# Three-layer compressed interaction network with a dense top MLP

A Trainium2 kernel in raw Bass, and a series of changes to it. Each change is traced through the code, then its result is given.

Sixteen streams of 64 samples pass through three layers as the 48 phases of `ORDER`, with two streams interleaved in slots `s = stream % 2`. Pool gathers embeddings into `emb`; sync stores them to `scratch` and loads them back as `base` and `rolled`. The vector engine and Pool multiply `rolled` by the slot's `xk_ps` or `xk_sb` into the rings `zd` and `zg`, and the tensor engine accumulates the weighted products in `acc`. The scalar engine's `evacuate` writes the ReLU of `acc` as the next layer's operand and into `relu_ab`, which `reduce_d` sums into `zpart` for an MLP run once per pair of streams. Every engine follows its own program, and hand-placed semaphore counts give the only order between engines.

## The inputs

The reference program's inputs, by name, type and shape:

~~~text
dense_ctx: float32 [1024, 16]
ids: int32 [1024, 32]
tbl_0: float32 [1250, 16]
tbl_1: float32 [1000, 16]
tbl_2: float32 [1000, 16]
tbl_3: float32 [1000, 16]
tbl_4: float32 [125000, 16]
tbl_5: float32 [1250, 16]
tbl_6: float32 [12500, 16]
tbl_7: float32 [1000, 16]
tbl_8: float32 [1000, 16]
tbl_9: float32 [12500, 16]
tbl_10: float32 [1000, 16]
tbl_11: float32 [12500, 16]
tbl_12: float32 [12500, 16]
tbl_13: float32 [12500, 16]
tbl_14: float32 [1000, 16]
tbl_15: float32 [1250, 16]
tbl_16: float32 [1000, 16]
tbl_17: float32 [125000, 16]
tbl_18: float32 [1250, 16]
tbl_19: float32 [1000, 16]
tbl_20: float32 [12500, 16]
tbl_21: float32 [12500, 16]
tbl_22: float32 [12500, 16]
tbl_23: float32 [1250, 16]
tbl_24: float32 [125000, 16]
tbl_25: float32 [1000, 16]
tbl_26: float32 [125000, 16]
tbl_27: float32 [1000, 16]
tbl_28: float32 [12500, 16]
tbl_29: float32 [125000, 16]
tbl_30: float32 [1250, 16]
tbl_31: float32 [1000, 16]
W_top1: float32 [208, 512]
b_top1: float32 [512]
W_top2: float32 [512, 256]
b_top2: float32 [256]
W_top3: float32 [256, 1]
L0_rec_W0: float32 [32, 32, 64]
L0_rec_W1: float32 [32, 64, 64]
L0_rec_W2: float32 [32, 64, 64]
~~~

## The kernel

This version passes the check below.

~~~python
from contextlib import ExitStack
import numpy as np
import concourse.bass as bass
from concourse import mybir
F32 = mybir.dt.float32
I32 = mybir.dt.int32
U32 = mybir.dt.uint32
ALU = mybir.AluOpType
ACT = mybir.ActivationFunctionType
AX_X = mybir.AxisListType.X
P = 128
FIELDS = 32
DIM = 16
BATCH = 1024
MAPS = 64
SAMPLES = 64
COLS = SAMPLES * DIM
HALF = 512
SH = SAMPLES // 2
STREAMS = BATCH // SAMPLES
TB = 2 * SAMPLES
TILES = BATCH // TB
GROUPS = P // FIELDS
GATHERS = SAMPLES // GROUPS
ROWS = 2 * FIELDS
NCH = FIELDS * MAPS // P
BASES = [1, 5, 9, 13, 0, 2, 3, 4, 6, 7, 8, 10, 11, 12, 14, 15]
L0CH = 4
H1, H2 = 512, 256
DENSE = 16
ZD_ROWS = MAPS + DENSE
Y_ROW = 96
ZD_BUFS = 3
ZG_BUFS = 4
DMA_RING = 8192
ORDER = [(0, 0), (0, 1), (1, 0), (0, 2), (1, 1)]
for _t in range(1, TILES):
    ORDER += [(2 * _t, 0), (2 * _t - 1, 2), (2 * _t, 1), (2 * _t + 1, 0), (2 * _t, 2), (2 * _t + 1, 1)]
ORDER += [(STREAMS - 1, 2)]
HEAD = 5
POOL_CHUNKS = {(0, 0): 0, (1, 0): 0, (0, 1): 4, (1, 1): 2, (0, 2): 4, (1, 2): 2}
POOL_CHUNKS_FIRST = {(0, 0): 0, (1, 0): 0, (0, 1): 0, (1, 1): 2, (0, 2): 0, (1, 2): 2}
SUMS_AFTER = [5, 5, 4]
GATHERS_FIRST = 51
GATHERS_BEFORE = 5
GATHERS_AFTER = {1: [4, 5], 2: [1, 1, 1, 5], 4: [3, 1, 1, 1], 5: [2, 2]}
class Plan:
    def __init__(self):
        self.dve, self.pool, self.merged = [], [], []
        nd = ng = 0
        for stream, layer in ORDER:
            n = L0CH if layer == 0 else NCH
            split = n - (POOL_CHUNKS if stream > 1 else POOL_CHUNKS_FIRST)[stream % 2, layer]
            dve = [("dve", nd + i, j, min(2, split - j)) for i, j in enumerate(range(0, split, 2))]
            pool = [("pool", ng + i, j, 1) for i, j in enumerate(range(split, n))]
            merged, taken = [], 0
            for i, item in enumerate(dve):
                merged.append(item)
                while taken < len(pool) and (taken + 1) * len(dve) <= (i + 1) * (len(pool) + 1):
                    merged.append(pool[taken])
                    taken += 1
            self.dve.append(dve)
            self.pool.append(pool)
            self.merged.append(merged + pool[taken:])
            nd += len(dve)
            ng += len(pool)
PLAN = Plan()
def phase_of(stream, layer):
    return ORDER.index((stream, layer))
def before_in_slot(q):
    same = [x for x in range(q) if ORDER[x][0] % 2 == ORDER[q][0] % 2]
    return same[-1] if same else None
def sums_at():
    items = [(q, x) for q in range(len(ORDER)) for x in range(len(PLAN.dve[q]))]
    at = []
    for q, (_, layer) in enumerate(ORDER):
        i = items.index((q, len(PLAN.dve[q]) - 1)) + SUMS_AFTER[layer]
        at.append(items[i] if i < len(items) else None)
    return at
def evacuations(q):
    return sum(layer < 2 for _, layer in ORDER[:q + 1])
def build_cin_tower(nc, ids, dense_t, tables, w0a, w0b, w12, wtop1, btop1, wtop2, btop2, wtop3, eye, out):
    with ExitStack() as ctx:
        def sb(name, shape, dt=F32):
            return ctx.enter_context(nc.sbuf_tensor(name, shape, dt))
        def psum(name, shape):
            return ctx.enter_context(nc.psum_tensor(name, shape, F32))
        def sem(name):
            return ctx.enter_context(nc.semaphore(name))
        rolled = sb("rolled", [P, 2, NCH, COLS])
        zd = sb("zd", [P, ZD_BUFS, 2, COLS])
        zg = sb("zg", [P, ZG_BUFS, COLS])
        xk_sb = sb("xk_sb", [P, 2, COLS])
        base = sb("base", [P, COLS])
        relu_ab = sb("relu_ab", [P, 2, HALF])
        emb = sb("emb", [P, 2, GATHERS * DIM])
        ids_sb = sb("ids_sb", [P, 1 + STREAMS * GATHERS], I32)
        index = sb("index", [P, STREAMS * GATHERS], I32)
        w0 = sb("w0", [P, L0CH + 1, MAPS])
        w12_sb = sb("w12_sb", [P, 2, NCH, MAPS])
        wt1a = sb("wt1a", [P, H1])
        wt1b = sb("wt1b", [ZD_ROWS, H1])
        wt2 = sb("wt2", [P, H1 // P, H2])
        wt3 = sb("wt3", [P, H2 // P])
        bt1 = sb("bt1", [P, H1 // P])
        bt2 = sb("bt2", [P, H2 // P])
        eye_sb = sb("eye_sb", [P, P])
        zpart = sb("zpart", [P, 2, 3, 2, SH])
        z01 = sb("z01", [P, TB])
        z2d_y = sb("z2d_y", [P, BATCH])
        h1 = sb("h1", [P, H1 // P, TB])
        h2 = sb("h2", [P, H2 // P, TB])
        z2d, y_sb = z2d_y[0:ZD_ROWS, :], z2d_y[Y_ROW:Y_ROW + 1, :]
        w0rev = zg[:, 0, 0:L0CH * MAPS].rearrange("p (j k) -> p j k", k=MAPS)
        acc = psum("acc", [P, 2, HALF])
        xk_ps = psum("xk_ps", [P, 2, COLS])
        stage = psum("stage", [P, HALF])
        mlp = psum("mlp", [P, HALF])
        scratch = nc.dram_tensor("x0_scratch", [STREAMS, ROWS, COLS], F32, kind="Internal").ap()
        first_ids_in = sem("first_ids_in")
        later_ids_in = sem("later_ids_in")
        first_index = sem("first_index")
        later_index = sem("later_index")
        w0_in = sem("w0_in")
        w0_ready = sem("w0_ready")
        const_in = sem("const_in")
        const_count = 16 * 10
        gathered = [sem("gathered_a"), sem("gathered_b")]
        scratch_in = [sem("scratch_a_in"), sem("scratch_b_in")]
        base_in = sem("base_in")
        rolled_in = [[sem(f"rolled_{'ab'[s]}{j}_in") for j in range(NCH)] for s in range(2)]
        base_ps = sem("base_ps")
        squares_ready = sem("squares_ready")
        zd_ready = sem("zd_ready")
        zd_used = sem("zd_used")
        zg_ready = sem("zg_ready")
        zg_used = sem("zg_used")
        xk_ps_ready = sem("xk_ps_ready")
        xk_sb_ready = sem("xk_sb_ready")
        relu_ready = sem("relu_ready")
        reduced = sem("reduced")
        zsum_done = sem("zsum_done")
        zsum_sb = sem("zsum_sb")
        h1_done = sem("h1_done")
        h1_sb = sem("h1_sb")
        h2_done = sem("h2_done")
        h2_sb = sem("h2_sb")
        y_done = sem("y_done")
        y_ready = sem("y_ready")
        last_z01_done = sem("last_z01_done")
        last_z01_sb = sem("last_z01_sb")
        last_z2_done = sem("last_z2_done")
        last_z2_sb = sem("last_z2_sb")
        last_h1_done = sem("last_h1_done")
        last_h1_sb = sem("last_h1_sb")
        last_h2_done = sem("last_h2_done")
        last_h2_sb = sem("last_h2_sb")
        out_done = sem("out_done")
        block = ctx.enter_context(nc.Block())
        def repeated(x, w):
            return bass.AP(x.tensor, x.offset, [x.ap[0], [0, w], x.ap[-1]])
        def by_half(x):
            return x.rearrange("p (s h b) -> p s h b", s=2, h=2)
        last_h1_bank = [xk_ps[:, 0, 0:TB], xk_ps[:, 0, HALF:HALF + TB], stage[:, 0:TB], acc[:, 0, 0:TB]]
        last_h2_bank = [mlp[:, 0:TB], acc[:, 1, 0:TB]]
        last_y_bank = xk_ps[0:1, 0, 0:TB]
        @block.sync
        def _(sp):
            def store_scratch(i):
                sp.wait_ge(gathered[i % 2], 16 * GATHERS * (i // 2 + 1))
                for copy in range(2):
                    sp.dma_start(scratch[i, copy * FIELDS:(copy + 1) * FIELDS, :].rearrange(
                        "f (g c) -> (f g) c", g=GROUPS), emb[:, i % 2, :]).then_inc(scratch_in[i % 2], 16)
            def rows_from(first, i, step):
                return bass.AP(scratch.tensor, scratch.offset + (i * ROWS + first) * COLS,
                               [[COLS, FIELDS], [step * COLS, GROUPS], [1, COLS]])
            def load_stream(i):
                s = i % 2
                sp.wait_ge(scratch_in[s], 32 * (i // 2 + 1))
                if i > 0:
                    sp.wait_ge(base_ps, 2 * i)
                    sp.wait_ge(squares_ready, i)
                sp.dma_start(base[:, :], rows_from(0, i, 0)).then_inc(base_in, 16)
                order = PLAN.merged[phase_of(i - 2, 2) if i > 1 else phase_of(i, 1)]
                for who, n, first, w in order:
                    if i > 1:
                        sp.wait_ge(zd_ready if who == "dve" else zg_ready, n + 1)
                    for j in range(first, first + w):
                        sp.dma_start(rolled[:, s, j, :], rows_from(BASES[j], i, 1)).then_inc(rolled_in[s][j], 16)
            sp.dma_start(ids_sb[:, 0:1 + GATHERS], ids[:, 0:1 + GATHERS]).then_inc(first_ids_in, 16)
            sp.dma_start(ids_sb[:, 1 + GATHERS:], ids[:, 1 + GATHERS:]).then_inc(later_ids_in, 16)
            sp.dma_start(w0[:, :, :], w0a).then_inc(w0_in, 16)
            sp.dma_start(w0rev, w0b).then_inc(w0_in, 16)
            sp.dma_start(w12_sb[:, 0, :, :], w12[0]).then_inc(const_in, 16)
            sp.dma_start(w12_sb[:, 1, :, :], w12[1]).then_inc(const_in, 16)
            sp.dma_start(eye_sb[:, :], eye).then_inc(const_in, 16)
            sp.dma_start(wt1a[:, :], wtop1[0:P, :]).then_inc(const_in, 16)
            sp.dma_start(wt1b[:, :], wtop1[P:P + ZD_ROWS, :]).then_inc(const_in, 16)
            sp.dma_start(wt2[:, :, :], wtop2.rearrange("(c p) n -> p c n", p=P)).then_inc(const_in, 16)
            sp.dma_start(wt3[:, :], wtop3).then_inc(const_in, 16)
            sp.dma_start(bt1[:, :], btop1).then_inc(const_in, 16)
            sp.dma_start(bt2[:, :], btop2).then_inc(const_in, 16)
            sp.dma_start(z2d[MAPS:ZD_ROWS, :], dense_t).then_inc(const_in, 16)
            for i in range(STREAMS):
                store_scratch(i)
                load_stream(i)
            sp.wait_ge(y_ready, TILES)
            sp.dma_start(out.rearrange("b o -> o b"), y_sb[:, :]).then_inc(out_done, 16)
            sp.wait_ge(out_done, 16)
        @block.gpsimd
        def _(pool):
            def gather(g):
                i, c = g // GATHERS, g % GATHERS
                if c == 0:
                    if i == 1:
                        pool.wait_ge(later_index, 1)
                    if i > 1:
                        pool.wait_ge(scratch_in[i % 2], 32 * (i // 2))
                pool.indirect_dma_start(emb[:, i % 2, c * DIM:(c + 1) * DIM], None, tables,
                                        bass.IndirectOffsetOnAxis(index[:, g:g + 1].bitcast(U32), 0)
                                        ).then_inc(gathered[i % 2], 16)
            def product(q, n, j):
                stream, layer = ORDER[q]
                s = stream % 2
                if n >= ZG_BUFS:
                    pool.wait_ge(zg_used, n - ZG_BUFS + 1)
                if layer == 1:
                    pool.wait_ge(rolled_in[s][j], 16 * (stream // 2 + 1))
                nc.gpsimd.tensor_tensor(zg[:, n % ZG_BUFS, :], rolled[:, s, j, :], xk_sb[:, s, :],
                                        ALU.mult).then_inc(zg_ready, 1)
            total = STREAMS * GATHERS
            pool.wait_ge(first_index, 1)
            done = 0
            def gathers(n):
                nonlocal done
                for g in range(done, min(total, done + n)):
                    gather(g)
                    done = g + 1
            gathers(GATHERS_FIRST)
            for q in range(len(ORDER)):
                k = (q - HEAD) % 6
                if q >= HEAD and k == 0:
                    gathers(GATHERS_BEFORE)
                if PLAN.pool[q]:
                    pool.wait_ge(xk_sb_ready, 4 * evacuations(before_in_slot(q)))
                for x, (_, n, j, _) in enumerate(PLAN.pool[q]):
                    product(q, n, j)
                    if k in GATHERS_AFTER:
                        gathers(GATHERS_AFTER[k][x])
        @block.vector
        def _(dve):
            dve.wait_ge(first_ids_in, 16)
            nc.vector.tensor_tensor(index[:, 0:GATHERS], ids_sb[:, 1:1 + GATHERS],
                                    ids_sb[:, 0:1].to_broadcast([P, GATHERS]), ALU.add).then_inc(first_index, 1)
            dve.wait_ge(later_ids_in, 16)
            nc.vector.tensor_tensor(index[:, GATHERS:], ids_sb[:, 1 + GATHERS:],
                                    ids_sb[:, 0:1].to_broadcast([P, (STREAMS - 1) * GATHERS]),
                                    ALU.add).then_inc(later_index, 1)
            dve.wait_ge(w0_in, 32)
            nc.vector.tensor_tensor(w0[:, 0:L0CH, :], w0[:, 0:L0CH, :], w0rev,
                                    ALU.add).then_inc(w0_ready, 1)
            def reduce_d(q):
                stream, layer = ORDER[q]
                s, t = stream % 2, stream // 2
                if layer == 0 and s == 0 and t > 1:
                    dve.wait_ge(zsum_done, t - 1)
                dve.wait_ge(relu_ready, q + 1)
                nc.vector.tensor_reduce(zpart[:, t % 2, layer, s, :],
                                        relu_ab[:, s, :].rearrange("p (b d) -> p b d", d=DIM),
                                        AX_X, ALU.add).then_inc(reduced, 1)
            sums = sums_at()
            for q, (stream, layer) in enumerate(ORDER):
                s = stream % 2
                if layer == 0:
                    dve.wait_ge(base_ps, 2 * (stream + 1))
                else:
                    dve.wait_ge(xk_ps_ready, 4 * evacuations(before_in_slot(q)))
                for x, (_, n, j, w) in enumerate(PLAN.dve[q]):
                    if n >= ZD_BUFS:
                        dve.wait_ge(zd_used, n - ZD_BUFS + 1)
                    for c in range(j, j + w):
                        if layer == 0 or (layer == 1 and c >= L0CH):
                            dve.wait_ge(rolled_in[s][c], 16 * (stream // 2 + 1))
                    nc.vector.tensor_tensor(zd[:, n % ZD_BUFS, 0:w, :], rolled[:, s, j:j + w, :],
                                            repeated(xk_ps[:, s, :], w), ALU.mult).then_inc(zd_ready, 1)
                    for r in range(q):
                        if sums[r] == (q, x):
                            reduce_d(r)
            for r in range(len(ORDER)):
                if sums[r] is None:
                    reduce_d(r)
        @block.scalar
        def _(act):
            def base_to_ps(i):
                s = i % 2
                act.wait_ge(base_in, 16 * (i + 1))
                for h in range(2):
                    nc.scalar.copy(xk_ps[:, s, h * HALF:(h + 1) * HALF],
                                   base[:, h * HALF:(h + 1) * HALF]).then_inc(base_ps, 1)
                nc.scalar.activation(xk_sb[:, s, :], base[:, :], ACT.Square).then_inc(squares_ready, 1)
            def evacuate(q):
                stream, layer = ORDER[q]
                s = stream % 2
                who, n, _, _ = PLAN.merged[q][-1]
                act.wait_ge(zd_used if who == "dve" else zg_used, n + 1)
                if layer < 2:
                    for dst, ready in ((xk_ps, xk_ps_ready), (xk_sb, xk_sb_ready)):
                        for h in range(2):
                            for copy in range(2):
                                nc.scalar.activation(
                                    dst[copy * MAPS:(copy + 1) * MAPS, s, h * HALF:(h + 1) * HALF],
                                    acc[h * MAPS:(h + 1) * MAPS, s, :], ACT.Relu).then_inc(ready, 1)
                before = before_in_slot(q)
                if before is not None:
                    act.wait_ge(reduced, before + 1)
                nc.scalar.activation(relu_ab[:, s, :], acc[:, s, :], ACT.Relu).then_inc(relu_ready, 1)
            def zsum_to_sb(m):
                act.wait_ge(zsum_done, m + 1)
                nc.scalar.copy(z01[:, :], mlp[:, 0:TB]).then_inc(zsum_sb, 1)
                nc.scalar.copy(z2d[0:MAPS, m * TB:(m + 1) * TB], mlp[0:MAPS, TB:2 * TB]).then_inc(zsum_sb, 1)
            def h1_to_sb(m):
                act.wait_ge(h1_done, m + 1)
                for c in range(H1 // P):
                    nc.scalar.activation(h1[:, c, :], mlp[:, c * TB:(c + 1) * TB], ACT.Relu,
                                         bias=bt1[:, c:c + 1]).then_inc(h1_sb, 1)
            def h2_to_sb(m):
                act.wait_ge(h2_done, m + 1)
                for c in range(H2 // P):
                    nc.scalar.activation(h2[:, c, :], mlp[:, c * TB:(c + 1) * TB], ACT.Relu,
                                         bias=bt2[:, c:c + 1]).then_inc(h2_sb, 1)
            def y_to_sb(m):
                act.wait_ge(y_done, m + 1)
                nc.scalar.copy(y_sb[:, m * TB:(m + 1) * TB], mlp[0:1, 0:TB]).then_inc(y_ready, 1)
            base_to_ps(0)
            evacuate(0)
            base_to_ps(1)
            for q in range(1, len(ORDER)):
                stream, layer = ORDER[q]
                k = (q - HEAD) % 6 if q >= HEAD else None
                m = (q - HEAD) // 6
                if q == HEAD:
                    act.wait_ge(const_in, const_count)
                if q < len(ORDER) - 1:
                    if k == 2:
                        zsum_to_sb(m)
                    if k == 4:
                        h1_to_sb(m)
                    if k == 5:
                        h2_to_sb(m)
                evacuate(q)
                if k == 5:
                    y_to_sb(m)
                if layer == 2 and stream + 2 < STREAMS:
                    base_to_ps(stream + 2)
            act.wait_ge(last_z01_done, 1)
            nc.scalar.copy(z01[:, :], stage[:, 0:TB]).then_inc(last_z01_sb, 1)
            m = TILES - 1
            act.wait_ge(last_z2_done, 1)
            nc.scalar.copy(z2d[0:MAPS, m * TB:], mlp[0:MAPS, TB:2 * TB]).then_inc(last_z2_sb, 1)
            for c in range(H1 // P):
                act.wait_ge(last_h1_done, c + 1)
                nc.scalar.activation(h1[:, c, :], last_h1_bank[c], ACT.Relu, bias=bt1[:, c:c + 1]
                                     ).then_inc(last_h1_sb, 1)
            for c in range(H2 // P):
                act.wait_ge(last_h2_done, c + 1)
                nc.scalar.activation(h2[:, c, :], last_h2_bank[c], ACT.Relu, bias=bt2[:, c:c + 1]
                                     ).then_inc(last_h2_sb, 1)
            act.wait_ge(y_done, TILES)
            nc.scalar.copy(y_sb[:, m * TB:], last_y_bank).then_inc(y_ready, 1)
        @block.tensor
        def _(pe):
            def phase(q, between=None):
                stream, layer = ORDER[q]
                s = stream % 2
                merged = PLAN.merged[q]
                before = before_in_slot(q)
                if before is not None:
                    pe.wait_ge(relu_ready, before + 1)
                for i, (who, n, j, w) in enumerate(merged):
                    pe.wait_ge(zd_ready if who == "dve" else zg_ready, n + 1)
                    for c in range(w):
                        weights = w0[:, j + c, :] if layer == 0 else w12_sb[:, layer - 1, j + c, :]
                        z = zd[:, n % ZD_BUFS, c, :] if who == "dve" else zg[:, n % ZG_BUFS, :]
                        for h in range(2):
                            end = nc.tensor.matmul(acc[h * MAPS:(h + 1) * MAPS, s, :], weights,
                                                   z[:, h * HALF:(h + 1) * HALF],
                                                   start=(i == 0 and c == 0),
                                                   stop=(i == len(merged) - 1 and c == w - 1))
                    end.then_inc(zd_used if who == "dve" else zg_used, 1)
                    if layer == 0 and i == 0:
                        pe.wait_ge(squares_ready, stream + 1)
                        for h in range(2):
                            nc.tensor.matmul(acc[h * MAPS:(h + 1) * MAPS, s, :], w0[:, L0CH, :],
                                             xk_sb[:, s, h * HALF:(h + 1) * HALF], start=False, stop=False)
                    if between is not None and i == len(merged) * 2 // 3:
                        between()
            def half_sums(m, dst, layer):
                for h in range(2):
                    end = nc.tensor.matmul(by_half(dst)[:, :, h, :], eye_sb[:, h * MAPS:(h + 1) * MAPS],
                                           zpart[:, m % 2, layer, :, :], start=True, stop=True)
                return end
            def zsum(m):
                pe.wait_ge(reduced, phase_of(2 * m + 1, 2) + 1)
                if m > 0:
                    pe.wait_ge(y_ready, m)
                half_sums(m, mlp[0:MAPS, 0:TB], 0)
                half_sums(m, mlp[MAPS:P, 0:TB], 1)
                half_sums(m, mlp[0:MAPS, TB:2 * TB], 2).then_inc(zsum_done, 1)
            def mlp1(m):
                pe.wait_ge(zsum_sb, 2 * (m + 1))
                for c in range(H1 // P):
                    dst = mlp[:, c * TB:(c + 1) * TB]
                    nc.tensor.matmul(dst, wt1a[:, c * P:(c + 1) * P], z01[:, :], start=True, stop=False)
                    end = nc.tensor.matmul(dst, wt1b[:, c * P:(c + 1) * P], z2d[:, m * TB:(m + 1) * TB],
                                           start=False, stop=True)
                end.then_inc(h1_done, 1)
            def mlp2(m):
                pe.wait_ge(h1_sb, 4 * (m + 1))
                for c in range(H2 // P):
                    for k in range(H1 // P):
                        end = nc.tensor.matmul(mlp[:, c * TB:(c + 1) * TB], wt2[:, k, c * P:(c + 1) * P],
                                               h1[:, k, :], start=(k == 0), stop=(k == H1 // P - 1))
                end.then_inc(h2_done, 1)
            def mlp3(m):
                pe.wait_ge(h2_sb, 2 * (m + 1))
                for k in range(H2 // P):
                    end = nc.tensor.matmul(mlp[0:1, 0:TB], wt3[:, k:k + 1], h2[:, k, :],
                                           start=(k == 0), stop=(k == H2 // P - 1))
                end.then_inc(y_done, 1)
            pe.wait_ge(w0_ready, 1)
            pe.wait_ge(const_in, const_count)
            def last_sums():
                pe.wait_ge(reduced, phase_of(STREAMS - 1, 1) + 1)
                half_sums(TILES - 1, stage[0:MAPS, 0:TB], 0)
                half_sums(TILES - 1, stage[MAPS:P, 0:TB], 1).then_inc(last_z01_done, 1)
            for q in range(HEAD):
                phase(q)
            for m in range(TILES - 1):
                q = HEAD + 6 * m
                phase(q)
                phase(q + 1)
                phase(q + 2, lambda: zsum(m))
                phase(q + 3)
                phase(q + 4, lambda: mlp1(m))
                phase(q + 5, lambda: mlp2(m))
                mlp3(m)
            phase(len(ORDER) - 1, last_sums)
            m = TILES - 1
            pe.wait_ge(last_z01_sb, 1)
            pe.wait_ge(relu_ready, len(ORDER) - 1)
            for c in range(H1 // P):
                nc.tensor.matmul(last_h1_bank[c], wt1a[:, c * P:(c + 1) * P], z01[:, :], start=True, stop=False)
            pe.wait_ge(y_ready, m)
            pe.wait_ge(reduced, len(ORDER))
            half_sums(m, mlp[0:MAPS, TB:2 * TB], 2).then_inc(last_z2_done, 1)
            pe.wait_ge(last_z2_sb, 1)
            for c in range(H1 // P):
                nc.tensor.matmul(last_h1_bank[c], wt1b[:, c * P:(c + 1) * P], z2d[:, m * TB:],
                                 start=False, stop=True).then_inc(last_h1_done, 1)
            for k in range(H1 // P):
                pe.wait_ge(last_h1_sb, k + 1)
                for c in range(H2 // P):
                    end = nc.tensor.matmul(last_h2_bank[c], wt2[:, k, c * P:(c + 1) * P], h1[:, k, :],
                                           start=(k == 0), stop=(k == H1 // P - 1))
                    if k == H1 // P - 1:
                        end.then_inc(last_h2_done, 1)
            for k in range(H2 // P):
                pe.wait_ge(last_h2_sb, k + 1)
                end = nc.tensor.matmul(last_y_bank, wt3[:, k:k + 1], h2[:, k, :],
                                       start=(k == 0), stop=(k == H2 // P - 1))
            end.then_inc(y_done, 1)
def layout(inputs):
    p = np.arange(P)
    base = np.array(BASES)
    m = (base[:, None] + p[None, :] % 4 + p[None, :] // 4) % FIELDS
    h = np.broadcast_to(p % MAPS, m.shape)
    w12 = np.stack([np.asarray(inputs[f"L0_rec_W{n}"])[m, h].transpose(1, 0, 2) for n in (1, 2)])
    W0 = np.asarray(inputs["L0_rec_W0"])
    h0 = np.broadcast_to(p // 4, m.shape)
    w0a = np.zeros((P, L0CH + 1, MAPS), np.float32)
    w0a[:, 0:L0CH] = W0[m, h0].transpose(1, 0, 2)[:, 0:L0CH]
    w0a[0:P:4, L0CH] = W0[np.arange(FIELDS), np.arange(FIELDS)]
    w0b = np.array(W0[h0, m].transpose(1, 0, 2)[:, 0:L0CH])
    w0b[3:P:4, L0CH - 1] = 0.0
    tables = [np.asarray(inputs[f"tbl_{f}"]) for f in range(FIELDS)]
    first = np.concatenate([[0], np.cumsum([len(x) for x in tables])[:-1]]).astype(np.int32)
    ids = np.asarray(inputs["ids"]).reshape(STREAMS, GROUPS, GATHERS, FIELDS).transpose(3, 1, 0, 2)
    ids = np.concatenate([np.repeat(first, GROUPS)[:, None], ids.reshape(P, STREAMS * GATHERS)], axis=1)
    return {
        "ids": ids.astype(np.int32),
        "dense_t": np.asarray(inputs["dense_ctx"]).T,
        "tables": np.concatenate(tables),
        "w0a": w0a, "w0b": w0b, "w12": w12,
        "wtop1": np.asarray(inputs["W_top1"]), "btop1": np.asarray(inputs["b_top1"]).reshape(-1, P).T,
        "wtop2": np.asarray(inputs["W_top2"]), "btop2": np.asarray(inputs["b_top2"]).reshape(-1, P).T,
        "wtop3": np.asarray(inputs["W_top3"]).reshape(-1, P).T,
        "eye": np.eye(P, dtype=np.float32),
    }
def kernel(**inputs):
    from concourse import bacc
    from concourse.bass_utils import run_bass_kernel_spmd
    arrays = {f"{k}_in": np.ascontiguousarray(v) for k, v in layout(inputs).items()}
    nc = bacc.Bacc("TRN2", target_bir_lowering=False, num_devices=1,
                   dynamic_dma_scratch_size=DMA_RING)
    aps = {k[:-3]: nc.dram_tensor(k, v.shape, mybir.dt.from_np(v.dtype), kind="ExternalInput").ap()
           for k, v in arrays.items()}
    out = nc.dram_tensor("y_out", (BATCH, 1), F32, kind="ExternalOutput").ap()
    build_cin_tower(nc, out=out, **aps)
    r = run_bass_kernel_spmd(nc, [arrays], core_ids=[0])
    return r.results[0]["y_out"]
~~~

## The check

Each version is built for the chip and then run in the instruction-level simulator with its race detector on. The run must end, and the outputs must be finite and agree with the reference within bounds. A version can fail by a data race (a PSUM bank conflict among them), a semaphore race, a deadlock, NaN or inf, wrong values, a read of memory that it has not written, or a refusal by the build. The simulator fills memory that was never written with NaN and refuses most reads of bytes that still belong to an earlier tile.

## Change 1, to the kernel above

~~~diff
--- before.py
+++ after.py
@@ -268,27 +268,29 @@
                 nc.vector.tensor_reduce(zpart[:, t % 2, layer, s, :],
                                         relu_ab[:, s, :].rearrange("p (b d) -> p b d", d=DIM),
                                         AX_X, ALU.add).then_inc(reduced, 1)
-            sums = sums_at()
-            for q, (stream, layer) in enumerate(ORDER):
-                s = stream % 2
-                if layer == 0:
-                    dve.wait_ge(base_ps, 2 * (stream + 1))
-                else:
-                    dve.wait_ge(xk_ps_ready, 4 * evacuations(before_in_slot(q)))
-                for x, (_, n, j, w) in enumerate(PLAN.dve[q]):
-                    if n >= ZD_BUFS:
-                        dve.wait_ge(zd_used, n - ZD_BUFS + 1)
-                    for c in range(j, j + w):
-                        if layer == 0 or (layer == 1 and c >= L0CH):
-                            dve.wait_ge(rolled_in[s][c], 16 * (stream // 2 + 1))
-                    nc.vector.tensor_tensor(zd[:, n % ZD_BUFS, 0:w, :], rolled[:, s, j:j + w, :],
-                                            repeated(xk_ps[:, s, :], w), ALU.mult).then_inc(zd_ready, 1)
-                    for r in range(q):
-                        if sums[r] == (q, x):
-                            reduce_d(r)
-            for r in range(len(ORDER)):
-                if sums[r] is None:
-                    reduce_d(r)
+            sums_first = {(1, 3): 0, (3, 1): 1, (3, 4): 2, (4, 4): 3, (5, 4): 4}
+            sums_after = {(1, 1): -1, (2, 2): 0, (2, 5): 1, (3, 4): 2, (4, 4): 3, (5, 4): 4}
+            for t in range(TILES):
+                for k in range(6):
+                    q = 6 * t + k
+                    stream, layer = ORDER[q]
+                    s = stream % 2
+                    if layer == 0:
+                        dve.wait_ge(base_ps, 2 * (stream + 1))
+                    else:
+                        dve.wait_ge(xk_ps_ready, 4 * evacuations(before_in_slot(q)))
+                    for x, (_, n, j, w) in enumerate(PLAN.dve[q]):
+                        if n >= ZD_BUFS:
+                            dve.wait_ge(zd_used, n - ZD_BUFS + 1)
+                        for c in range(j, j + w):
+                            if layer == 0 or (layer == 1 and c >= L0CH):
+                                dve.wait_ge(rolled_in[s][c], 16 * (stream // 2 + 1))
+                        nc.vector.tensor_tensor(zd[:, n % ZD_BUFS, 0:w, :], rolled[:, s, j:j + w, :],
+                                                repeated(xk_ps[:, s, :], w), ALU.mult).then_inc(zd_ready, 1)
+                        which = (sums_first if t == 0 else sums_after).get((k, x))
+                        if which is not None:
+                            reduce_d(6 * t + which)
+            reduce_d(6 * TILES - 1)
         @block.scalar
         def _(act):
             def base_to_ps(i):
@@ -334,26 +336,34 @@
             base_to_ps(0)
             evacuate(0)
             base_to_ps(1)
-            for q in range(1, len(ORDER)):
-                stream, layer = ORDER[q]
-                k = (q - HEAD) % 6 if q >= HEAD else None
-                m = (q - HEAD) // 6
-                if q == HEAD:
-                    act.wait_ge(const_in, const_count)
-                if q < len(ORDER) - 1:
-                    if k == 2:
-                        zsum_to_sb(m)
-                    if k == 4:
-                        h1_to_sb(m)
-                    if k == 5:
-                        h2_to_sb(m)
+            evacuate(1)
+            evacuate(2)
+            evacuate(3)
+            base_to_ps(2)
+            evacuate(4)
+            evacuate(5)
+            base_to_ps(3)
+            act.wait_ge(const_in, const_count)
+            for t in range(1, TILES):
+                last = t == TILES - 1
+                q = 6 * t
                 evacuate(q)
-                if k == 5:
-                    y_to_sb(m)
-                if layer == 2 and stream + 2 < STREAMS:
-                    base_to_ps(stream + 2)
-            act.wait_ge(last_z01_done, 1)
-            nc.scalar.copy(z01[:, :], stage[:, 0:TB]).then_inc(last_z01_sb, 1)
+                evacuate(q + 1)
+                zsum_to_sb(t - 1)
+                evacuate(q + 2)
+                h1_to_sb(t - 1)
+                evacuate(q + 3)
+                h2_to_sb(t - 1)
+                evacuate(q + 4)
+                if not last:
+                    base_to_ps(2 * t + 2)
+                y_to_sb(t - 1)
+                if last:
+                    act.wait_ge(last_z01_done, 1)
+                    nc.scalar.copy(z01[:, :], stage[:, 0:TB]).then_inc(last_z01_sb, 1)
+                evacuate(q + 5)
+                if not last:
+                    base_to_ps(2 * t + 3)
             m = TILES - 1
             act.wait_ge(last_z2_done, 1)
             nc.scalar.copy(z2d[0:MAPS, m * TB:], mlp[0:MAPS, TB:2 * TB]).then_inc(last_z2_sb, 1)
~~~

The change rewrites the vector and scalar loops in rounds of six phases, placing every `reduce_d` but the last from a fixed table and spelling out the order of `evacuate` and `base_to_ps`. Two things are to be checked: whether every `(k, x)` key names an item that `PLAN.dve` contains, so each phase is reduced, and whether `base_to_ps(3)` writes `xk_ps` and `xk_sb` only after stream 1's last products.

Phase 5 is `(2, 0)`, whose four chunks make two vector items, so `x` is 0 or 1 there. The key `(5, 4)` of `sums_first` matches nothing and `reduce_d(4)` is never called. In later rounds `(2, 2)` and `(2, 5)` name layer-0 phases of two items as well. Reductions are missing, but the first scalar wait they touch is in `evacuate(6)`, for `reduced` at 5.

Before `evacuate(6)` the scalar engine runs `evacuate(5)` and then `base_to_ps(3)`. That call copies `base` into `xk_ps[:, 1, ...]` after waiting only for `base_in` at 64. Phase 6 is `(1, 2)`, and its seven vector items, numbers 29 to 35, read `repeated(xk_ps[:, s, :], w)` in the same slot. The scalar engine's latest news of the vector engine is `evacuate(5)`'s wait for `zd_used` at 29, which covers items through 28. Sync's load of `base` waits for `scratch_in`, `base_ps` and `squares_ready`, and none of these follows phase 6's vector items.

The copy and those reads are therefore unordered on one PSUM bank. The Trainium skill's page on PSUM calls this a collision for any two engines in one bank and quadrant.

Verdict: it fails with a data race.

Result: the version failed with a data race.

~~~text
PsumBankConflict: PSUM bank conflict (core 0): Activation WRITE(xk_ps) and the earlier DVE READ(xk_ps) both use PSUM bank 4, partitions 0-31, and nothing orders them: the earlier instruction is DVE instruction #43 and engine Activation is only synchronized with DVE instructions through #36. Two engines may not access one 2048-byte PSUM bank within the same 32-partition quadrant at the same time, reads included and whether or not their bytes overlap (here partitions 0-127 on DVE and 0-127 on Activation): the bank is one single-ported RAM per partition and the hardware does not arbitrate. On trn2 the NEFF runs to completion and NRT reports TRAINIUM_NC_ERROR_TYPE_PSUM_COLLISION (NRT_EXEC_COMPLETED_WITH_ERR, code 1004), a colliding read can return corrupted data and a colliding Activation or DVE write is mostly dropped; measured for every pairing of a PE write, an Activation read or write and a DVE read or write in one block, clean across quadrants and across banks. Order the two with a semaphore wait, or put them on different banks. (neuron-cc's scheduler fences such pairs, in a pass concourse does not run; Tile serializes the accesses to each PSUM bank.)
[cut]
~~~

## Change 2, to the kernel above

~~~diff
--- before.py
+++ after.py
@@ -429,29 +429,31 @@
                 end.then_inc(y_done, 1)
             pe.wait_ge(w0_ready, 1)
             pe.wait_ge(const_in, const_count)
-            def last_sums():
-                pe.wait_ge(reduced, phase_of(STREAMS - 1, 1) + 1)
-                half_sums(TILES - 1, stage[0:MAPS, 0:TB], 0)
-                half_sums(TILES - 1, stage[MAPS:P, 0:TB], 1).then_inc(last_z01_done, 1)
-            for q in range(HEAD):
+            for q in range(6):
                 phase(q)
-            for m in range(TILES - 1):
-                q = HEAD + 6 * m
+            for t in range(1, TILES):
+                q = 6 * t
                 phase(q)
                 phase(q + 1)
-                phase(q + 2, lambda: zsum(m))
+                zsum(t - 1)
+                phase(q + 2)
+                mlp1(t - 1)
                 phase(q + 3)
-                phase(q + 4, lambda: mlp1(m))
-                phase(q + 5, lambda: mlp2(m))
-                mlp3(m)
-            phase(len(ORDER) - 1, last_sums)
+                mlp2(t - 1)
+                phase(q + 4)
+                mlp3(t - 1)
+                if t == TILES - 1:
+                    pe.wait_ge(reduced, q + 4)
+                    half_sums(t, stage[0:MAPS, 0:TB], 0)
+                    half_sums(t, stage[MAPS:P, 0:TB], 1).then_inc(last_z01_done, 1)
+                phase(q + 5)
             m = TILES - 1
             pe.wait_ge(last_z01_sb, 1)
-            pe.wait_ge(relu_ready, len(ORDER) - 1)
+            pe.wait_ge(relu_ready, 6 * m + 5)
             for c in range(H1 // P):
                 nc.tensor.matmul(last_h1_bank[c], wt1a[:, c * P:(c + 1) * P], z01[:, :], start=True, stop=False)
             pe.wait_ge(y_ready, m)
-            pe.wait_ge(reduced, len(ORDER))
+            pe.wait_ge(reduced, 6 * TILES)
             half_sums(m, mlp[0:MAPS, TB:2 * TB], 2).then_inc(last_z2_done, 1)
             pe.wait_ge(last_z2_sb, 1)
             for c in range(H1 // P):
~~~

The change regroups the tensor engine's phases in rounds of six and runs `zsum`, `mlp1`, `mlp2` and the last partial sums between phases rather than inside them. Two things are to be checked: whether each of these steps still runs before any phase that needs the evacuation queued behind it, and whether `reduced` at `q + 4` covers every `zpart` entry that the sums into `stage` read.

On the scalar engine `zsum_to_sb` stands before `evacuate(7)`, `h1_to_sb` before `evacuate(9)`, `h2_to_sb` before `evacuate(10)`, and `y_to_sb` before `evacuate(11)`. The tensor engine needs these evacuations in phases 9, 10, 12 and 12, through its own waits or the vector engine's `reduce_d` waits. It now issues `zsum(0)` after phase 7, `mlp1(0)` after 8, `mlp2(0)` after 9 and `mlp3(0)` after 10. Each step comes before the phase that needs it, and rounds repeat this by six, so nothing blocks.

In the last round `q` is 42, so `pe.wait_ge(reduced, q + 4)` asks for 46 and covers phases 0 to 45. The sums into `stage` read `zpart[:, 1, 1, :, :]`, whose stream 15 part comes from phase 46, `(15, 1)`. `reduce_d(46)` follows vector item `x` of 4 in phase 47, and that item waits for `zd_used` to count item 1 of phase 47. Phase 47's matmuls are issued after these sums, and the Trainium skill's TensorE page states that matmuls complete in program order.

The read therefore always precedes the write, with no race. It takes stream 11's layer-1 sums from tile 5, and samples 960 to 1023 get wrong outputs.

Verdict: it gives wrong values.

Result: the version gave wrong values.

~~~text
output 0 (1024, 1): relative error 3.657e-02 (under 2e-2 is asked for); farthest at (973, 0): 17.794187545776367 for 10.02242660522461
~~~

## Change 3, to the kernel above

~~~diff
--- before.py
+++ after.py
@@ -201,9 +201,19 @@
             sp.dma_start(bt1[:, :], btop1).then_inc(const_in, 16)
             sp.dma_start(bt2[:, :], btop2).then_inc(const_in, 16)
             sp.dma_start(z2d[MAPS:ZD_ROWS, :], dense_t).then_inc(const_in, 16)
-            for i in range(STREAMS):
-                store_scratch(i)
-                load_stream(i)
+            store_scratch(0)
+            load_stream(0)
+            store_scratch(1)
+            load_stream(1)
+            store_scratch(2)
+            load_stream(2)
+            store_scratch(3)
+            load_stream(3)
+            for t in range(2, TILES):
+                store_scratch(2 * t)
+                store_scratch(2 * t + 1)
+                load_stream(2 * t)
+                load_stream(2 * t + 1)
             sp.wait_ge(y_ready, TILES)
             sp.dma_start(out.rearrange("b o -> o b"), y_sb[:, :]).then_inc(out_done, 16)
             sp.wait_ge(out_done, 16)
~~~

The change unrolls sync's first four store and load pairs and, from stream 4 on, stores both streams of a pair to scratch before loading either. Two things are to be checked: whether stream 5's gathers can complete without an evacuation that the scalar engine reaches only after `base_to_ps(4)`, and whether each `emb` half is stored before the `scratch_in` wait of its next gathers needs it.

`store_scratch(5)` waits for `gathered_b` at 768, so gathers 80 to 95 must finish. The first batch is 51; phase 4 brings it to 55, phase 5 to 60, phase 6 to 69, phase 7 to 77, phase 9 to 83, phase 10 to 87 and phase 11 to 92. Gathers 92 to 95 follow the first Pool product of phase 12. That phase waits for `xk_sb_ready` at `4 * evacuations(before_in_slot(q))`, which is 32 and needs `evacuate(10)`.

The scalar engine has `base_to_ps(4)` between `evacuate(9)` and `evacuate(10)`. There the count is 28, and the call waits for `base_in` at 80. The fifth `base` load is in `load_stream(4)`, which sync issues after `store_scratch(5)`. `gathered_b` stops at 704, and sync, Pool and scalar wait on one another.

The `emb` halves are in order. Gather 64 needs `scratch_in[0]` at 64, from streams 0 and 2, and gather 80 needs `scratch_in[1]` at 64, from streams 1 and 3. All four stores are issued before `store_scratch(5)`, so those waits clear and only the circle stops the kernel.

Verdict: it deadlocks.

Result: the version deadlocked.

~~~text
DeadlockException: Deadlock detected!
simulate(): machine quiescent with 25 timeline(s) still parked — deadlock:
  core 0 I-177: parked on SemWait { wait: SyncWait { sync_type: semaphore, id: 108, ant_name: Some("gathered_b"), wait_mode: sem_ge_imm, wait_value: Some(768), wait_reg: None }, receive_overhead_ns: 0 }
  core 0 I-1806: parked on SemWait { wait: SyncWait { sync_type: semaphore, id: 144, ant_name: Some("base_ps"), wait_mode: sem_ge_imm, wait_value: Some(10), wait_reg: None }, receive_overhead_ns: 11 }
  core 0 I-2565: parked on SemWait { wait: SyncWait { sync_type: semaphore, id: 111, ant_name: Some("base_in"), wait_mode: sem_ge_imm, wait_value: Some(80), wait_reg: None }, receive_overhead_ns: 8 }
[cut]
~~~

## Change 4, to the kernel above

~~~diff
--- before.py
+++ after.py
@@ -239,7 +239,8 @@
             gathers(GATHERS_FIRST)
             for q in range(len(ORDER)):
                 k = (q - HEAD) % 6
-                if q >= HEAD and k == 0:
+                more = q >= HEAD + 2
+                if more and k == 0:
                     gathers(GATHERS_BEFORE)
                 if PLAN.pool[q]:
                     pool.wait_ge(xk_sb_ready, 4 * evacuations(before_in_slot(q)))
~~~

The change holds back the `GATHERS_BEFORE` batch until the eighth phase, so the batch at phase `HEAD` is skipped and later gathers shift back by five. Two things are to be checked: whether stream 4's last gather is still issued without needing an evacuation that follows `base_to_ps(4)`, and whether the remaining gather slots still reach `total` in time for the last `store_scratch`.

The first batch is 51 and phase 4's two products add 4, giving 55. Phase 5 now adds nothing, phase 6 reaches 64, phase 7 reaches 72 and phase 9 reaches 78. Phase 10's first product is followed by 2 more, so gather 79 is issued after Pool product 12. That product needs `xk_sb_ready` at 28, completed by `evacuate(8)`; `zg_used` at 9, from phase 9's matmuls; and `rolled_in` from `load_stream(3)`, which sync issues before `store_scratch(4)`. `base_to_ps(4)` comes after `evacuate(9)`, so none of the three lies behind it. Stream 3's last gather, 63, follows phase 6's second product, which needs `evacuate(4)`, while `base_to_ps(3)` comes after `evacuate(6)`.

From phase 7 a round adds 8, 6, 4, 5 and 9, which is 32. Six rounds from 64 give 256, which is `total`, at the second product of phase 42, `(13, 2)`. `store_scratch(15)` waits for `gathered_b` at 2048, which is 128 gathers of 16 from the eight odd streams. Phase 42's Pool wait needs `evacuate(40)`, and `base_to_ps(15)` comes after `evacuate(42)`, so the last store is reached.

Verdict: it passes the check.

Result: the version passed the check.
